# A change to a kernel

A Trainium2 kernel in raw Bass. Each change is traced through the code before it is run; then its result is given, and at the end why.

## The inputs

The reference program's inputs, by name, type and shape:

~~~text
L0_attn_x: float32 [4, 512, 256]
L0_attn_Wq: float32 [256, 256]
L0_attn_Wk: float32 [256, 16]
L0_attn_Wv: float32 [256, 16]
L0_attn_Wo: float32 [256, 256]
L0_ffn_gate_w: float32 [8, 256]
L0_ffn_gate_bias: float32 [8]
L0_ffn_shared_gw: float32 [704, 256]
L0_ffn_shared_dw: float32 [256, 352]
L0_ffn_up_w: float32 [8, 352, 256]
L0_ffn_down_w: float32 [8, 256, 176]
L1_attn_in_proj_w: float32 [1280, 256]
L1_attn_dt_in_proj_w: float32 [128, 256]
L1_attn_dt_proj_w: float32 [512, 128]
L1_attn_dt_proj_b: float32 [512]
L1_attn_conv_w: float32 [512, 4]
L1_attn_conv_b: float32 [512]
L1_attn_A_log: float32 [512, 16]
L1_attn_D: float32 [512]
L1_attn_out_proj_w: float32 [256, 512]
L1_ffn_gate_w: float32 [64, 256]
L1_ffn_gu_w: float32 [64, 128, 256]
L1_ffn_dp_w: float32 [64, 256, 64]
L1_ffn_sh_gate_w: float32 [64, 256]
L1_ffn_sh_up_w: float32 [64, 256]
L1_ffn_sh_down_w: float32 [256, 64]
L1_ffn_sh_gate1_w: float32 [1, 256]
~~~

## The kernel

This version passes the check below. Parts that the changes do not touch are left out, as marked.

~~~python
from contextlib import ExitStack
import concourse.bass as bass
from concourse import mybir
P = 128
ALU = mybir.AluOpType
ACT = mybir.ActivationFunctionType
AX = mybir.AxisListType
F32 = mybir.dt.float32
F32R = mybir.dt.float32r
BF16 = mybir.dt.bfloat16
U32 = mybir.dt.uint32
NEG = -1.0e30
TAKEN = -3.0e38
RING = 2
WSLOTS = 4
LEAD = 2
DECAYS = 4
def split_rows(tile, rows, expert_rows, experts):
    lo, hi = tile * P, tile * P + P
    cut = next((e * expert_rows for e in range(1, experts + 1) if lo < e * expert_rows < hi), lo + 64)
    return [(0, cut - lo, min(lo // expert_rows, experts)), (cut - lo, P, min(cut // expert_rows, experts))]
def macaron_kernel(nc, a, out):
    NBATCH, SEQ, C = a["L0_attn_x"].shape
    KT = C // P
    NT = SEQ // P
    T = NBATCH * SEQ
    EPS = 1e-5
    HEADS = C // a["L0_attn_Wk"].shape[1]
    HD = a["L0_attn_Wk"].shape[1]
    SCALE = float(HD) ** -0.5
    HPT = P // HD
    E0, G0ROWS, _ = a["L0_ffn_up_w"].shape
    H0 = G0ROWS // 2
    HS = a["L0_ffn_shared_dw"].shape[1]
# ... lines 35 to 39 left out
    PAIRS = E1 // 2
    TILES1 = PAIRS + 1
    R0, R1 = E0 + 1, E1 + 1
    DI, NST = a["L1_attn_A_log"].shape
    DXB = 128
    XH = DXB // NST
    REP = DI // DXB
    JT = DI // P
    OZ, OX, OB, OC = 0, DI, 2 * DI, 2 * DI + DXB
    WIN = OC + DI
    TAPS = a["L1_attn_conv_w"].shape[1]
    REC = 2 * KT * P + C
    assert (SEQ, C, KT, NT, HD, NST, JT, REP, H1, TOP0) == (512, 256, 2, 4, 16, 16, 4, 4, 64, 2)
    with ExitStack() as ctx:
        def sb(name, shape, dt=F32):
            return ctx.enter_context(nc.sbuf_tensor(name, shape, dt))
        def sem(name):
            return ctx.enter_context(nc.semaphore(name))
        wrec0 = nc.dram_tensor("wrec0", (TILES0, P, 2 * REC), F32, kind="Internal").ap()
        wrec1 = nc.dram_tensor("wrec1", (TILES1, P, 2 * REC), F32, kind="Internal").ap()
        route_t = nc.dram_tensor("route_t", (R1, T), F32, kind="Internal").ap()
# ... lines 61 to 109 left out
        XPAD = SEQ + TAPS - 1
        ARENA = RING * XPAD + (NBATCH * KT + 6 * RING + DECAYS + 3) * SEQ
        arena = sb("arena", [P, ARENA])
        wts = [sq[:, c, 1, :] for c in range(RING)]
        def region(at, *dims):
            n = 1
            for d in dims:
                n *= d
            names = "abcd"[:len(dims)]
            v = arena[:, at:at + n]
            if len(dims) > 1:
                v = v.rearrange(f"p ({' '.join(names)}) -> p {' '.join(names)}",
                                **{k: d for k, d in zip(names[1:], dims[1:])})
            return v, at + n
# ... lines 124 to 149 left out
        xact, o = region(o, RING, SEQ)
        dt, o = region(o, RING, SEQ)
        sp_e, o = region(o, SEQ)
        sp_1, o = region(o, SEQ)
# ... lines 154 to 166 left out
        ps = ctx.enter_context(nc.psum_tensor("ps", [P, 8, SEQ], F32))
        x_loaded = sem("x_loaded")
        w_loaded = sem("w_loaded")
        small_loaded = sem("small_loaded")
        consts = sem("consts")
        m_turned = sem("m_turned")
        small_ready = sem("small_ready")
        padded = sem("padded")
        attn_out = sem("attn_out")
        out_turned = sem("out_turned")
        m_kept = sem("m_kept")
        a_ready = sem("a_ready")
        stage_loaded = [sem(f"stage_loaded{i}") for i in range(WSLOTS)]
        rec_turned = sem("rec_turned")
        rec_hi = sem("rec_hi")
        rec_lo = sem("rec_lo")
        rec_stored = [sem(f"rec_stored{i}") for i in range(WSLOTS)]
        e_loaded = [sem(f"e_loaded{i}") for i in range(WSLOTS)]
        e_stored = [sem(f"e_stored{i}") for i in range(WSLOTS)]
        e_turned = sem("e_turned")
        e_hi = sem("e_hi")
        e_lo = sem("e_lo")
        mean_ready = sem("mean_ready")
        centred = sem("centred")
        squared = sem("squared")
        var_ready = sem("var_ready")
        log_done = sem("log_done")
        rstd_ready = sem("rstd_ready")
        xn_ready = sem("xn_ready")
        xn_hi = sem("xn_hi")
        xn_lo = sem("xn_lo")
        logits_ready = sem("logits_ready")
        route_dve = sem("route_dve")
        route_exp = sem("route_exp")
        route_ready = sem("route_ready")
        route_turned = sem("route_turned")
        route_kept = sem("route_kept")
        route_stored = sem("route_stored")
        wrec_in = [sem(f"wrec_in{i}") for i in range(WSLOTS)]
        wbc_in = [sem(f"wbc_in{i}") for i in range(RING)]
        gate_ready = sem("gate_ready")
        up_ready = sem("up_ready")
        silu_done = sem("silu_done")
        prod_done = sem("prod_done")
        weighted = sem("weighted")
        hid_hi = sem("hid_hi")
        hid_lo = sem("hid_lo")
        down_done = sem("down_done")
        x_updated = sem("x_updated")
        xn_copied = sem("xn_copied")
        qkv_ready = sem("qkv_ready")
        q_kept = sem("q_kept")
        k_kept = sem("k_kept")
        v_kept = sem("v_kept")
        score_ready = sem("score_ready")
        max_found = sem("max_found")
        negmax = sem("negmax")
        prob_ready = sem("prob_ready")
        prob_turned = sem("prob_turned")
        probT_kept = sem("probT_kept")
        pv_done = sem("pv_done")
        inv_ready = sem("inv_ready")
        o_normed = sem("o_normed")
        o_turned = sem("o_turned")
        o_kept = sem("o_kept")
        b_ready = sem("b_ready")
        b_hi = sem("b_hi")
        b_lo = sem("b_lo")
        dt_in_ready = sem("dt_in_ready")
        dt_in_kept = sem("dt_in_kept")
        bq_in = [sem(f"bq_in{j}") for j in range(JT)]
        proj_ready = sem("proj_ready")
        proj_taken = sem("proj_taken")
        diagonals = sem("diagonals")
        dt_abs = sem("dt_abs")
        dt_exp = sem("dt_exp")
        dt_one = sem("dt_one")
        dt_lost = sem("dt_lost")
        dt_log = sem("dt_log")
        dt_sum = sem("dt_sum")
        dt_done = sem("dt_done")
        dtx_done = sem("dtx_done")
        skip_set = sem("skip_set")
        c_lo = sem("c_lo")
        b_spread = sem("b_spread")
        c_spread = sem("c_spread")
        decay_ready = sem("decay_ready")
        bx_done = sem("bx_done")
        scanned = sem("scanned")
        hc_done = sem("hc_done")
        y_added = sem("y_added")
        y_gated = sem("y_gated")
        y_out = sem("y_out")
        stored = sem("stored")
        past_sp, past_pool, past_pe, past_dve = (sem(f"past_{e}") for e in ("sp", "pool", "pe", "dve"))
        out_kept = sem("out_kept")
        block = ctx.enter_context(nc.Block())
        F0A, ATT, F0B, F1A, SSM, F1B = range(6)
        ROUTED = {F0A: 0, F0B: 1, F1A: 2, F1B: 3}
        TILES = {F0A: TILES0, F0B: TILES0, F1A: TILES1, F1B: TILES1}
        FFNS = [F0A, F0B, F1A, F1B]
        PAIRS_OF = NBATCH // 2
        NCONST = 24
        D0 = 18
        D1 = 15
        def tiles_before(layer, pr):
            return sum(PAIRS_OF * TILES[f] for f in FFNS if f < layer) + pr * TILES[layer]
        def slot_uses(layer, s):
            return len([t for t in range(TILES[layer]) if t % WSLOTS == s])
        def slot_count(layer, pr, s):
            return sum(PAIRS_OF * slot_uses(f, s) for f in FFNS if f < layer) + pr * slot_uses(layer, s)
        def ring_uses(layer, s):
            return len([t for t in range(TILES[layer]) if t % RING == s])
        def ring_count(layer, pr, s):
            return sum(PAIRS_OF * ring_uses(f, s) for f in FFNS if f < layer) + pr * ring_uses(layer, s)
        def dve_route_before(layer, chunk):
            n = 0
            for f in FFNS:
                if f < layer:
                    n = n + NBATCH * (D0 if f in (F0A, F0B) else D1)
            return n + chunk * (D0 if layer in (F0A, F0B) else D1)
        def ROUTED_EXP(layer, chunk):
            return ROUTED[layer] * NBATCH + chunk
        def x_before(layer):
            return KT * NBATCH * layer + (KT * (NBATCH * (JT - 1) + 1) if layer > SSM else 0)
        JOBS = 5
        PROJ_BANK = (4, 5, 4, 5, 4)
        PARTS = (1, KT, TAPS, KT, KT)
        JOB_NAMES = ("dt", "x", "conv", "C", "z")
        PE_AT = {"dt": 0, "x": 1, "put": 3, "conv": 5, "C": 10, "z": 13}
        ACT_AT = {"skip": 2, "dt": 3, "x": 5, "log": 7, "conv": 12, "C": 12, "z": 14}
        POOL_AT = {"dtx": 13}
        DVE_AT = {"add": 5, "one": 6, "sum": 8, "done": 9, "C": 12}
        STEPS = JT * NST
        NPREP = TILES0 + 1
        EPB = PAIRS // NBATCH
        def weight_pieces(g):
            if g == TILES0:
                return [(0, H1, a["L1_ffn_sh_gate_w"], a["L1_ffn_sh_up_w"], a["L1_ffn_sh_down_w"])]
            found, r, end = [], g * P, min(g * P + P, ROWS0)
            up, down = a["L0_ffn_up_w"], a["L0_ffn_down_w"]
            shared, sdown = a["L0_ffn_shared_gw"], a["L0_ffn_shared_dw"]
            while r < end:
                e = min(r // H0, E0)
                i = r - e * H0
                m = min((H0 if e < E0 else HS) - i, end - r)
                if e < E0:
                    w = up[e, i:i + m, :], up[e, H0 + i:H0 + i + m, :], down[e, :, i:i + m]
                else:
                    w = shared[HS + i:HS + i + m, :], shared[i:i + m, :], sdown[:, i:i + m]
                found.append((r - g * P, r - g * P + m, *w))
                r += m
            return found
        def padding(g):
            return {TILES0 - 1: ROWS0 - P * (TILES0 - 1), NPREP - 1: H1}.get(g, P)
        def stage_count(g):
            return 48 * sum(len(weight_pieces(x)) for x in range(g % WSLOTS, g + 1, WSLOTS))
        @block.sync
        def _(sp):
            xr = a["L0_attn_x"].rearrange("b (t p) c -> p (b t) c", p=P)
            sp.dma_start(xnat[:, :].rearrange("p (t c) -> p t c", c=C), xr[:, 0:8, :]).then_inc(x_loaded, 16)
            sp.dma_start(xnat2[:, :].rearrange("p (t c) -> p t c", c=C), xr[:, 8:16, :]).then_inc(x_loaded, 16)
            sp.dma_start(st_in, a["L1_attn_in_proj_w"].rearrange("(r p) c -> p r c", p=P)).then_inc(w_loaded, 16)
            sp.dma_start(st_dtin, a["L1_attn_dt_in_proj_w"]).then_inc(w_loaded, 16)
            sp.dma_start(st_dt, a["L1_attn_dt_proj_w"].rearrange("(j p) c -> p j c", p=P)).then_inc(w_loaded, 16)
            sp.dma_start(st_out, a["L1_attn_out_proj_w"].rearrange("(k p) c -> p k c", p=P)).then_inc(w_loaded, 16)
            sp.dma_start(st_g0[0:E0, :], a["L0_ffn_gate_w"]).then_inc(w_loaded, 16)
            sp.dma_start(st_g1[0:E1, :], a["L1_ffn_gate_w"]).then_inc(w_loaded, 16)
            sp.dma_start(st_g1[E1:R1, :], a["L1_ffn_sh_gate1_w"]).then_inc(w_loaded, 16)
            def store_record(g):
                sp.wait_ge(rec_lo, g + 1 + RING)
                dst = wrec0[g] if g < TILES0 else wrec1[PAIRS]
                sp.dma_start(dst, wslot[:, g % WSLOTS, :, :].rearrange("p h w -> p (h w)").bitcast(F32)
                             ).then_inc(rec_stored[g % WSLOTS], 16)
            for g in range(NPREP):
                s = g % WSLOTS
                if g >= WSLOTS:
                    sp.wait_ge(rec_turned, g - WSLOTS + 1)
                for first, end, gate, up, down in weight_pieces(g):
                    dst = stage[:, s, 2, :].rearrange("p (k r) -> p k r", k=KT)[:, :, first:end]
                    sp.dma_start(stage[first:end, s, 0, :], gate).then_inc(stage_loaded[s], 16)
                    sp.dma_start(stage[first:end, s, 1, :], up).then_inc(stage_loaded[s], 16)
                    sp.dma_start(dst, down.rearrange("(k p) r -> p k r", p=P)).then_inc(stage_loaded[s], 16)
                if g >= WSLOTS:
                    store_record(g - WSLOTS)
            for g in range(NPREP - WSLOTS, NPREP):
                store_record(g)
            for s in range(WSLOTS):
                sp.wait_ge(rec_stored[s], 16 * len(range(s, NPREP, WSLOTS)))
            sp.sem_inc(route_stored, 16 * RING)
            for s in range(WSLOTS):
                sp.sem_inc(e_stored[s], 16)
            def route_out(layer, c, chunk, routed):
                sp.wait_ge(route_kept, routed + 1)
                sp.sem_inc(past_sp, 1)
                rows = R0 if layer in (F0A, F0B) else R1
                sp.dma_start(route_t.rearrange("r (b s) -> r b s", s=SEQ)[0:rows, chunk, :],
                             wts[c][0:rows, :]).then_inc(route_stored, 16)
            def load_record(layer, t, s, g):
                src = wrec0 if layer in (F0A, F0B) else wrec1
                sp.wait_ge(down_done, 2 * (g - WSLOTS + 1) + RING)
                sp.sem_inc(past_sp, 1)
                sp.dma_start(wslot[:, s, :, :].rearrange("p h w -> p (h w)").bitcast(F32), src[bass.ds(t, 1), :, :].rearrange("t p w -> (t p) w")).then_inc(wrec_in[s], 16)
            def load_routing(pr, r, g, pieces):
                sp.wait_ge(weighted, 2 * (g - RING + 1) + RING)
                sp.sem_inc(past_sp, 1)
                for lo, hi, row in pieces:
                    src = route_t.rearrange("r (q s) -> r q s", s=SEQ)[bass.ds(row, 1), bass.ds(2 * pr, 2), :]
                    sp.dma_start(wbc[lo:hi, r, :, :], src.broadcast_to([hi - lo, 2, SEQ])).then_inc(wbc_in[r], 16)
            def ffn(layer):
                n = TILES[layer]
                with sp.Fori(0, PAIRS_OF) as pr:
                    base = tiles_before(layer, pr)
                    sp.wait_ge(down_done, 2 * base + RING)
                    sp.sem_inc(past_sp, 1)
                    for t in range(WSLOTS):
                        src = wrec0 if layer in (F0A, F0B) else wrec1
                        sp.dma_start(wslot[:, t, :, :].rearrange("p h w -> p (h w)").bitcast(F32), src[t]).then_inc(wrec_in[t], 16)
                    for c in range(2):
                        route_out(layer, c, 2 * pr + c, ROUTED[layer] * NBATCH + 2 * pr + c)
                    sp.wait_ge(route_stored, 16 * (ROUTED[layer] * NBATCH + 2 * pr) + 32 + 16 * RING)
                    sp.sem_inc(past_sp, 1)
                    if layer in (F0A, F0B):
                        for t in range(n):
                            load_routing(pr, t % RING, base + t, split_rows(t, ROWS0, H0, E0))
                            if WSLOTS <= t + LEAD < n:
                                load_record(layer, t + LEAD, (t + LEAD) % WSLOTS, base + t + LEAD)
                    else:
                        rows = [(2 * t, 2 * t + 1) if t < PAIRS else (E1, E1) for t in range(n)]
                        first, turns = WSLOTS - LEAD, PAIRS // WSLOTS - 1
                        for t in range(first):
                            load_routing(pr, t % RING, base + t, [(0, H1, rows[t][0]), (H1, P, rows[t][1])])
                        with sp.Fori(0, turns) as i:
                            for u in range(WSLOTS):
                                t = WSLOTS * i + first + u
                                load_routing(pr, (first + u) % RING, base + t, [(0, H1, 2 * t), (H1, P, 2 * t + 1)])
                                load_record(layer, t + LEAD, u, base + t + LEAD)
                        for t in range(WSLOTS * turns + first, n):
                            load_routing(pr, t % RING, base + t, [(0, H1, rows[t][0]), (H1, P, rows[t][1])])
                            if t + LEAD < n:
                                load_record(layer, t + LEAD, (t + LEAD) % WSLOTS, base + t + LEAD)
            def expert_records():
                gu, dp = a["L1_ffn_gu_w"], a["L1_ffn_dp_w"]
                sp.wait_ge(xn_ready, KT * NBATCH * (ATT + 1))
                with sp.Fori(0, PAIRS // WSLOTS) as h:
                    for u in range(WSLOTS):
                        E = WSLOTS * h + u
                        sp.wait_ge(e_turned, E + 1)
                        sp.sem_inc(past_sp, 1)
                        for q in range(2):
                            e = bass.ds(2 * E + q, 1)
                            rows = slice(q * H1, q * H1 + H1)
                            sp.dma_start(estage[u][rows, 0, :], gu[e, 0:H1, :].rearrange("e i c -> (e i) c")).then_inc(e_loaded[u], 16)
                            sp.dma_start(estage[u][rows, 1, :], gu[e, H1:2 * H1, :].rearrange("e i c -> (e i) c")).then_inc(e_loaded[u], 16)
                            sp.dma_start(estage[u][:, 2, :].rearrange("p (k r) -> p k r", k=KT)[:, :, rows],
                                         dp[e, :, :].rearrange("e (k p) r -> p (e k) r", p=P)).then_inc(e_loaded[u], 16)
                    for u in range(WSLOTS):
                        E = WSLOTS * h + u
                        sp.wait_ge(e_lo, E + 2)
                        sp.sem_inc(past_sp, 1)
                        sp.dma_start(wrec1[bass.ds(E, 1), :, :].rearrange("t p w -> (t p) w"),
# ... lines 428 to 431 left out
                def move_b(b, j):
                    rows = slice(2 * NST * j, 2 * NST * (j + 1))
                    sp.dma_start(bqh[:, j, :].bitcast(F32), bh_all[rows, b, :].bitcast(F32)).then_inc(bq_in[j], 16)
                    sp.dma_start(bql[:, j, :].bitcast(F32), bl_all[rows, b, :].bitcast(F32)).then_inc(bq_in[j], 16)
# ... lines 436 to 488 left out
        TURNED = turned_groups()
        NX = NBATCH * KT
        def turned_after(g):
            per = -(-len(TURNED) // NPREP)
            return list(enumerate(TURNED))[per * g:per * g + per]
        UNITS = []
# ... lines 495 to 498 left out
        NU = len(UNITS)
        PER_PAIR = NU // EPB
        @block.gpsimd
        def _(pool):
            done = [0]
            def link(ins):
                done[0] += 1
                ins.then_inc(consts, 1)
                pool.wait_ge(consts, done[0])
# ... lines 508 to 549 left out
            def weigh(q, c, r):
                pool.wait_ge(prod_done, q + 1 + RING)
                pool.wait_ge(hid_lo, q + 1)
                pool.tensor_tensor(iw[:, c, :], prod[:, c, :], wbc[:, r, c, :], ALU.mult).then_inc(weighted, 1)
            def tile(layer, pr, t, r, nth, base):
                pool.wait_ge(wbc_in[r], 32 * (ring_count(layer, pr, r) + nth + 1))
                for c in range(2):
                    weigh(2 * (base + t) + c, c, r)
            def ffn(layer):
                n = TILES[layer]
                with pool.Fori(0, PAIRS_OF) as pr:
                    base = tiles_before(layer, pr)
                    with pool.Fori(0, n // RING) as i:
                        for u in range(RING):
                            tile(layer, pr, RING * i + u, u, i, base)
                    for t in range(n // RING * RING, n):
                        tile(layer, pr, t, t % RING, t // RING, base)
            def ssm():
                def times_x(N, r):
                    pool.wait_ge(proj_taken, JOBS * N + 3 + RING)
                    pool.wait_ge(dt_done, N + 1)
                    pool.tensor_tensor(dtx[:, r, :], dt[:, r, :], xact[:, r, :], ALU.mult).then_inc(dtx_done, 1)
                times_x(0, 0)
                with pool.Fori(0, NBATCH) as b:
# ... lines 574 to 585 left out
            def attention():
                pool.wait_ge(xn_ready, KT * NBATCH * (ATT + 1))
                pool.tensor_copy(xn[:, 0, :, :], xns[:, 0, :, :]).then_inc(xn_copied, 1)
                with pool.Fori(0, NBATCH - 1) as b:
                    pool.wait_ge(qkv_ready, 4 * b + 4)
                    pool.sem_inc(past_pool, 1)
                    pool.tensor_copy(xn[:, 0, :, :], xns[:, b + 1, :, :]).then_inc(xn_copied, 1)
# ... lines 593 to 599 left out
        def _(pe):
# ... lines 601 to 629 left out
            def product(bank, pairs, start=True, stop=True):
                for n, (w, v) in enumerate(pairs):
                    last = pe.matmul(bank, w, v, start=start and n == 0, stop=stop and n == len(pairs) - 1)
                return last
            def normalise(layer, b, c, x_count):
                R = layer * NBATCH + b
                pe.wait_ge(x_updated, x_count + 1)
                product(ps[:, 4 + c, :], [(ones[:], xT[:, k, b, :]) for k in range(KT)]).then_inc(mean_ready, 1)
                return R
            def variance(R, c):
                pe.wait_ge(squared, R + 1)
                product(ps[:, 6 + c, :], [(ones[:], sq[:, c, k, :]) for k in range(KT)]).then_inc(var_ready, 1)
            def normalise_all(layer):
                for b in range(0, NBATCH, 2):
                    if b:
                        pe.wait_ge(centred, KT * (layer * NBATCH + b))
                    Rs = [normalise(layer, b + c, c, x_before(layer)) for c in range(2)]
                    if b:
                        pe.wait_ge(log_done, layer * NBATCH + b)
                    for c in range(2):
                        variance(Rs[c], c)
            def route(layer, R, c, routed):
                gw, E = (gw0, E0) if layer in (F0A, F0B) else (gw1, R1)
                pe.wait_ge(xn_ready, KT * (R + 1))
                for i in range(NT):
                    last = product(ps[:, 2 + c, i * E:i * E + E],
                                   [(xn[:, c, k, i * P:i * P + P], gw[:, k, :]) for k in range(KT)])
                last.then_inc(logits_ready, 1)
            def route_turn(layer, c, routed):
                rows = R0 if layer in (F0A, F0B) else R1
                pe.wait_ge(route_ready, routed + 2)
                for i in range(NT):
                    last = pe.transpose(ps[0:rows, c, i * P:i * P + P], wr[:, i, 0:rows], ident[:])
                last.then_inc(route_turned, 1)
            def gate_up(q, c, s):
                pe.wait_ge(silu_done, q + 1)
                for w, bank, free, ready in ((0, 4 + c, silu_done, gate_ready), (1, 6 + c, prod_done, up_ready)):
                    if w:
                        pe.wait_ge(prod_done, q + 1)
                    pairs = []
                    for k in range(KT):
                        at = slice((2 * k + w) * P, (2 * k + w + 1) * P)
                        pairs += [(wslot[:, s, 0, at], xnh[:, c, k, :]), (wslot[:, s, 0, at], xnl[:, c, k, :]),
                                  (wslot[:, s, 1, at], xnh[:, c, k, :])]
                    product(ps[:, bank, :], pairs).then_inc(ready, 1)
            def down(q, c, s, start=False, stop=False):
                pe.wait_ge(hid_lo, q + 1 + RING)
                for k in range(KT):
                    at = slice(2 * KT * P + k * P, 2 * KT * P + k * P + P)
                    for n, (w, v) in enumerate(((wslot[:, s, 0, at], iwh[:, c, :]), (wslot[:, s, 0, at], iwl[:, c, :]),
                                                (wslot[:, s, 1, at], iwh[:, c, :]))):
                        last = pe.matmul(ps[:, 2 * c + k, :], w, v, start=start and n == 0, stop=stop and n == 2,
                                         skip_group_check=True)
                last.then_inc(down_done, 1)
# ... lines 684 to 694 left out
                    def both(t, s, sprev, nth):
                        pe.wait_ge(wrec_in[s], 16 * (slot_count(layer, pr, s) + nth + 1))
                        for c in range(2):
                            down(2 * (base + t) - 2 + c, c, sprev)
                            gate_up(2 * (base + t) + c, c, s)
# ... lines 700 to 720 left out
                        down(2 * (base + n) - 2 + c, c, (n - 1) % WSLOTS, stop=True)
            def attention():
                normalise_all(ATT)
                pe.wait_ge(centred, KT * NBATCH * (ATT + 1))
                pe.wait_ge(log_done, NBATCH * (ATT + 1))
                with pe.Fori(0, NBATCH) as b:
                    pe.wait_ge(xn_copied, b + 1)
                    product(ps[:, 2, :], [(wk[:, k, :, :].rearrange("p m d -> p (m d)"), xn[:, 0, k, :]) for k in range(KT)]).then_inc(qkv_ready, 1)
                    pe.wait_ge(e_lo, EPB * b + 1)
                    for m in range(KT):
                        product(ps[:, m, :], [(wq[:, k, m * P:m * P + P], xn[:, 0, k, :]) for k in range(KT)]).then_inc(qkv_ready, 1)
                    for i in range(NT):
                        last = product(ps[:, 3, i * HD:i * HD + HD],
                                       [(xn[:, 0, k, i * P:i * P + P], wv[:, k, :]) for k in range(KT)])
                    last.then_inc(qkv_ready, 1)
                    pe.wait_ge(q_kept, KT * (b + 1))
                    pe.wait_ge(k_kept, HPT * (b + 1))
                    pe.wait_ge(v_kept, b + 1)
                    def scores(u):
                        U = NU * b + u
                        pe.wait_ge(prob_ready, U + 1)
                        for i, h, at, n in UNITS[u]:
                            pe.matmul(ps[:, 4 + u % RING, at * P:(at + n) * P], qT[:, h // HPT, i * P:i * P + P],
                                      kpad[:, h % HPT, 0:n * P], start=True, stop=False)
                            last = pe.matmul(ps[:, 4 + u % RING, (at + n - 1) * P:(at + n) * P], identb[:], maskb[:],
                                             start=False, stop=True)
                        last.then_inc(score_ready, 1)
                    def turn(u):
                        U = NU * b + u
                        pe.wait_ge(prob_ready, U + 1 + RING)
                        pe.wait_ge(probT_kept, U + 1)
                        for m in range(NT):
                            last = pe.transpose(ps[:, 6 + u % RING, m * P:m * P + P], prob[:, u % RING, m * P:m * P + P], ident[:])
                        last.then_inc(prob_turned, 1)
                    def values(u):
                        U = NU * b + u
                        pe.wait_ge(probT_kept, U + 1 + RING)
                        for i, h, at, n in UNITS[u]:
                            col = (i % 2) * C + h * HD
                            last = product(ps[:, 2 + i // 2, col:col + HD],
                                           [(probT[:, u % RING, (at + m) * P:(at + m + 1) * P], vt[:, m, :]) for m in range(n)])
                        last.then_inc(pv_done, 1)
                    def turn_experts(i):
                        s = i % WSLOTS
                        pe.wait_ge(e_loaded[s], 96 * (EPB // WSLOTS * b + i // WSLOTS) + 96)
                        pe.wait_ge(e_lo, EPB * b + i + 1)
                        for w in range(2):
                            for k in range(KT):
                                pe.transpose(ps[:, 0, (2 * k + w) * P:(2 * k + w + 1) * P], estage[s][:, w, k * P:k * P + P], ident[:])
                        for k in range(KT):
                            last = pe.transpose(ps[:, 1, k * P:k * P + P], estage[s][:, 2, k * P:k * P + P], ident[:])
                        last.then_inc(e_turned, 1)
                    for u in range(NU + 3):
                        if u < NU:
                            scores(u)
                        if u < NU and u % PER_PAIR == 1:
                            turn_experts(u // PER_PAIR)
                        if 2 <= u < NU + 2:
                            turn(u - 2)
                        if u >= 3:
                            values(u - 3)
                    pe.wait_ge(o_normed, 2 * (b + 1))
                    for m in range(KT):
                        for i in range(NT):
                            last = pe.transpose(ps[:, 4 + m, i * P:i * P + P], osb[:, i, m * P:m * P + P], ident[:])
                        last.then_inc(o_turned, 1)
                    pe.wait_ge(o_kept, KT * (b + 1))
                    for k in range(KT):
                        last = product(ps[:, 6 + k, :], [(wo[:, m, k * P:k * P + P], oT[:, m, :]) for m in range(KT)])
                    last.then_inc(attn_out, 1)
            def ssm():
                normalise_all(SSM)
                for b in range(NBATCH):
                    if b >= 2:
                        pe.wait_ge(b_lo, b - 1)
                        pe.wait_ge(dt_in_kept, b - 1)
                    pe.wait_ge(xn_ready, KT * (SSM * NBATCH + b + 1))
                    product(ps[:, (2 * b) % 4, :], [(w_in[:, k, OB:OB + P], xns[:, b, k, :]) for k in range(KT)]).then_inc(b_ready, 1)
                    product(ps[:, (2 * b + 1) % 4, :], [(w_dtin[:, k, :], xns[:, b, k, :]) for k in range(KT)]).then_inc(dt_in_ready, 1)
                def project(N, m, b, j, part):
                    if part == 0:
                        pe.wait_ge(proj_taken, JOBS * N + max(m, 1) + 1)
                        if m == 0:
                            pe.wait_ge(dt_in_kept, NBATCH)
                        if m == 2:
                            pe.wait_ge(proj_taken, JOBS * N + 2 + RING)
                        pe.sem_inc(past_pe, 1)
                    if m == 0:
                        w, v = w_dt[:, j * P:(j + 1) * P], dt_in[:, b, :]
                    elif m == 2:
                        w, v = convd[:, TAPS * j + part, :], xpad[:, j % RING, part:part + SEQ]
                    else:
                        at = {1: OX, 3: OC, 4: OZ}[m] + j * P
                        w, v = w_in[:, part, at:at + P], xns[:, b, part, :]
                    last = pe.matmul(ps[:, PROJ_BANK[m], :], w, v, start=part == 0, stop=part == PARTS[m] - 1,
                                     skip_group_check=True)
                    if part == PARTS[m] - 1:
                        last.then_inc(proj_ready, 1)
                def put_out(J, j, k):
                    if k == 0:
                        pe.wait_ge(y_gated, J + 1)
                        pe.wait_ge(x_updated, x_before(SSM) + KT * J + 1)
                    pe.matmul(ps[:, 6 + k, :], w_out[:, (j - 1) % JT, k * P:k * P + P], xact[:, (j - 1) % RING, :]).then_inc(y_out, 1)
                pe.wait_ge(diagonals, JT * TAPS)
                pe.wait_ge(centred, KT * NBATCH * (SSM + 1))
                pe.wait_ge(log_done, NBATCH * (SSM + 1))
                for m in range(JOBS):
                    for part in range(PARTS[m]):
                        project(0, m, 0, 0, part)
                pe.wait_ge(b_lo, NBATCH)
                with pe.Fori(0, NBATCH) as b:
                    after = (b + 1) % NBATCH
                    for j in range(JT):
                        J = JT * b + j
                        ahead = (J + 1, b, j + 1) if j < JT - 1 else (J + 1, after, 0)
                        pe.wait_ge(bq_in[j], 32 * b + 32)
                        pe.wait_ge(c_lo, J + 1)
                        for n in range(NST):
                            s = STEPS * b + NST * j + n
                            pe.wait_ge(bx_done, s + 1)
                            product(ps[:, n % RING, :], [(sel_b[:, n, :], bqh[:, j, :]), (sel_b[:, n, :], bql[:, j, :])]).then_inc(b_spread, 1)
                            pe.wait_ge(hc_done, s + 1)
                            product(ps[:, 2 + n % RING, :], [(sel_c[:, n, :], iwh[:, j % RING, :]), (sel_c[:, n, :], iwl[:, j % RING, :])]).then_inc(c_spread, 1)
                            for m, name in enumerate(JOB_NAMES):
                                if 0 <= n - PE_AT[name] < PARTS[m]:
                                    project(ahead[0], m, ahead[1], ahead[2], n - PE_AT[name])
                            if 0 <= n - PE_AT["put"] < KT:
                                put_out(J, j, n - PE_AT["put"])
                for k in range(KT):
                    put_out(NBATCH * JT, 0, k)
            pe.wait_ge(consts, NCONST)
            pe.wait_ge(small_ready, 3)
            pe.wait_ge(m_kept, len(TURNED))
            pe.wait_ge(rec_lo, NPREP + RING)
            pe.wait_ge(small_loaded, 160)
            ffn(F0A)
            attention()
            ffn(F0B)
            ffn(F1A)
            ssm()
            ffn(F1B)
            pe.wait_ge(x_updated, x_before(6) + 1)
            for g in range(8):
                if g >= RING:
                    pe.wait_ge(out_kept, g - RING + 1)
                for i in range(2):
                    t = 2 * g + i
                    for k in range(KT):
                        last = pe.transpose(ps[:, g % RING, i * C + k * P:i * C + k * P + P],
                                            xT[:, k, t // NT, (t % NT) * P:(t % NT + 1) * P], ident[:])
                last.then_inc(out_turned, 1)
        @block.scalar
        def _(act):
            with nc.allow_non_contiguous_dma(reason="columns of 512 parameters, once"):
                act.dma_start(bias0[:], a["L0_ffn_gate_bias"].rearrange("(o e) -> o e", o=1).broadcast_to([P, E0])).then_inc(small_loaded, 16)
                act.dma_start(conv_w[:], a["L1_attn_conv_w"].rearrange("(j p) k -> p j k", p=P)).then_inc(small_loaded, 16)
                act.dma_start(conv_b[:], a["L1_attn_conv_b"].rearrange("(j p) -> p j", p=P)).then_inc(small_loaded, 16)
                act.dma_start(dt_b[:], a["L1_attn_dt_proj_b"].rearrange("(j p) -> p j", p=P)).then_inc(small_loaded, 16)
                act.dma_start(d_skip[:], a["L1_attn_D"].rearrange("(j p) -> p j", p=P)).then_inc(small_loaded, 16)
                act.dma_start(a_neg[:], a["L1_attn_A_log"].rearrange("(j p) n -> p j n", p=P)).then_inc(small_loaded, 16)
                act.dma_start(wq[:], a["L0_attn_Wq"].rearrange("(k p) n -> p k n", p=P)).then_inc(small_loaded, 16)
                act.dma_start(wo[:], a["L0_attn_Wo"].rearrange("(k p) n -> p k n", p=P)).then_inc(small_loaded, 16)
                act.dma_start(wk[:, :, 0, :], a["L0_attn_Wk"].rearrange("(k p) n -> p k n", p=P)).then_inc(small_loaded, 16)
                act.dma_start(wv[:], a["L0_attn_Wv"].rearrange("(k p) n -> p k n", p=P)).then_inc(small_loaded, 16)
            act.wait_ge(small_loaded, 160)
            act.activation(a_neg[:], a_neg[:], ACT.Exp).then_inc(a_ready, 1)
            for g in range(NPREP):
                s, bank = g % WSLOTS, 2 * (g % RING)
                act.wait_ge(rec_turned, g + 1)
                if g >= WSLOTS:
                    act.wait_ge(rec_stored[s], 16 * (g // WSLOTS))
                act.activation(wslot[:, s, 0, :], ps[:, bank:bank + 2, :].rearrange("p k s -> p (k s)")[:, 0:REC],
                               ACT.Copy).then_inc(rec_hi, 1)
            act.sem_inc(silu_done, RING)
            act.sem_inc(proj_taken, RING)
            act.sem_inc(prob_ready, RING)
            def spread(layer, b, cs, into=None):
                R = [layer * NBATCH + b + c for c in cs]
                for c in cs:
                    act.wait_ge(centred, KT * (R[c] + 1))
                    act.activation(sq[:, c, :, :], xn[:, c, :, :] if into is None else into[c], ACT.Square).then_inc(squared, 1)
                for c in cs:
                    act.wait_ge(var_ready, R[c] + 1)
                    act.activation(sq[:, c, 0, :], ps[:, 6 + c, :], ACT.Ln, bias=epsc[:, 0:1]).then_inc(log_done, 1)
                for c in cs:
                    act.wait_ge(log_done, R[c] + 1)
                    act.activation(sq[:, c, 0, :], sq[:, c, 0, :], ACT.Exp, scale=-0.5).then_inc(rstd_ready, 1)
                return R
            def spread_all(layer):
                for b in range(0, NBATCH, 2):
                    if b:
                        act.wait_ge(xn_ready, KT * (layer * NBATCH + b))
                    spread(layer, b, (0, 1), [xns[:, b + c, :, :] for c in range(2)])
            def silu(q, c):
                act.wait_ge(gate_ready, q + 1)
                act.wait_ge(prod_done, q + 1)
                act.activation(gact[:, c, :], ps[:, 4 + c, :], ACT.Silu).then_inc(silu_done, 1)
            def hidden_hi(q, c):
                act.wait_ge(weighted, q + 1 + RING)
                act.wait_ge(down_done, q + 1)
                act.activation(iwh[:, c, :], iw[:, c, :], ACT.Copy).then_inc(hid_hi, 1)
            def ffn(layer):
                n = TILES[layer]
                with act.Fori(0, PAIRS_OF) as pr:
                    base = tiles_before(layer, pr)
                    R = spread(layer, 2 * pr, (0, 1))
                    for c in range(2):
                        act.wait_ge(xn_ready, KT * (R[c] + 1))
                        act.activation(xnh[:, c, :, :], xn[:, c, :, :], ACT.Copy).then_inc(xn_hi, 1)
                    for c in range(2):
                        routed = ROUTED[layer] * NBATCH + 2 * pr + c
                        if layer in (F0A, F0B):
                            act.wait_ge(logits_ready, routed + 1)
                            act.wait_ge(route_ready, routed + 1)
                            act.activation(ex[:, :, 0:E0], ps[:, 2 + c, 0:NT * E0].rearrange("p (i e) -> p i e", i=NT),
                                           ACT.Exp, scale=-1.0).then_inc(route_exp, 1)
                        else:
                            act.wait_ge(route_dve, dve_route_before(layer, 2 * pr + c) + 11)
                            act.activation(ex[:, :, 0:E1], ex[:, :, 0:E1], ACT.Exp)
                            act.activation(ex[:, :, E1:R1], lg[:, :, E1:R1], ACT.Exp, scale=-1.0).then_inc(route_exp, 1)
                    for c in range(2):
                        routed = ROUTED[layer] * NBATCH + 2 * pr + c
                        rows = R0 if layer in (F0A, F0B) else R1
                        act.wait_ge(route_turned, routed + 2)
                        act.wait_ge(route_stored, 16 * routed + 16)
                        act.activation(wts[c][0:rows, :], ps[0:rows, c, :], ACT.Copy).then_inc(route_kept, 1)
                    act.activation(tiny[:, 0:1], epsc[:, 0:1], ACT.Silu)
                    with act.Fori(0, n) as t:
                        for c in range(2):
                            silu(2 * (base + t) + c, c)
                            hidden_hi(2 * (base + t) + c, c)
            def attention():
                spread_all(ATT)
                with act.Fori(0, NBATCH) as b:
                    for m in range(KT):
                        act.wait_ge(qkv_ready, 4 * b + m + 2)
                        act.activation(qT[:, m, :], ps[:, m, :], ACT.Copy).then_inc(q_kept, 1)
                    act.wait_ge(qkv_ready, 4 * (b + 1))
                    act.activation(vt[:, :, :], ps[:, 3, 0:NT * HD].rearrange("p (i d) -> p i d", i=NT), ACT.Copy).then_inc(v_kept, 1)
                    act.wait_ge(inv_ready, b + 1)
                    for u in range(NU):
                        U, r = NU * b + u, u % RING
                        act.wait_ge(negmax, U + 1)
                        act.wait_ge(prob_turned, U + 1)
                        for p, (i, h, at, n) in enumerate(UNITS[u]):
                            last = act.activation(prob[:, r, at * P:(at + n) * P], ps[:, 4 + r, at * P:(at + n) * P], ACT.Exp,
                                                  bias=nb[:, r, p:p + 1], scale=SCALE, accum_out=psums[:, i, h:h + 1])
                        last.then_inc(prob_ready, 1)
                        if u % PER_PAIR == 2:
                            i = u // PER_PAIR
                            act.wait_ge(e_turned, EPB * b + i + 1 + WSLOTS)
                            act.wait_ge(e_stored[i % WSLOTS], 16 * (EPB // WSLOTS * b + i // WSLOTS) + 16)
                            act.activation(wslot[:, i % WSLOTS, 0, :], ps[:, 0:2, :].rearrange("p k s -> p (k s)")[:, 0:REC],
                                           ACT.Copy).then_inc(e_hi, 1)
                    for m in range(KT):
                        act.wait_ge(o_turned, KT * b + m + 1)
                        act.activation(oT[:, m, :], ps[:, 4 + m, :], ACT.Copy).then_inc(o_kept, 1)
            def ssm():
                spread_all(SSM)
                for b in range(NBATCH):
                    act.wait_ge(b_ready, b + 1)
# ... lines 982 to 984 left out
                def take(N, m, r, j, ring):
                    act.wait_ge(proj_ready, JOBS * N + m + 1)
                    bank = ps[:, PROJ_BANK[m], :]
                    if m == 0:
                        act.activation(dt[:, r, :], bank, ACT.Identity, bias=dt_b[:, j:j + 1]).then_inc(proj_taken, 1)
                    elif m == 1:
                        if ring:
                            act.wait_ge(bx_done, NST * (N - 1) + RING)
                        act.activation(xpad[:, r, TAPS - 1:XPAD], bank, ACT.Copy).then_inc(proj_taken, 1)
                    elif m == 2:
                        if ring:
                            act.wait_ge(y_out, KT * N)
                        act.activation(xact[:, r, :], bank, ACT.Silu, bias=conv_b[:, j:j + 1]).then_inc(proj_taken, 1)
                    elif m == 3:
                        if ring:
                            act.wait_ge(c_spread, NST * (N - 1) + RING)
                        act.activation(iwh[:, r, :], bank, ACT.Copy).then_inc(proj_taken, 1)
                    else:
                        if ring:
                            act.wait_ge(y_gated, N)
                        act.activation(zg[:, r, :], bank, ACT.Silu).then_inc(proj_taken, 1)
                def exp_abs(N, r, ring):
                    act.wait_ge(proj_taken, JOBS * N + 1 + RING)
                    if ring:
                        act.wait_ge(dt_done, N)
                    act.activation(sp_e, dt[:, r, :], ACT.Abs).then_inc(dt_abs, 1)
                    act.wait_ge(dt_abs, N + 1)
                    act.activation(sp_e, sp_e, ACT.Exp, scale=-1.0).then_inc(dt_exp, 1)
                def log_one(N):
                    act.wait_ge(dt_one, N + 1)
                    act.activation(sp_l, sp_1, ACT.Ln).then_inc(dt_log, 1)
                for m in range(JOBS):
                    take(0, m, 0, 0, False)
                exp_abs(0, 0, False)
                log_one(0)
                act.activation(tiny[:, 1:2], epsc[:, 0:1], ACT.Exp)
                with act.Fori(0, NBATCH) as b:
                    for j in range(JT):
# ... lines 1023 to 1025 left out
                        for n in range(NST):
                            s = STEPS * b + NST * j + n
                            act.wait_ge(scanned, s + 1)
                            act.activation(da[:, n % DECAYS, :], dt[:, r, :], ACT.Exp, scale=a_neg[:, j, n:n + 1]).then_inc(decay_ready, 1)
                            if n == ACT_AT["skip"]:
                                act.wait_ge(dtx_done, J + 1)
                                act.activation(xact[:, r, :], xact[:, r, :], ACT.Copy, scale=d_skip[:, j:j + 1]).then_inc(skip_set, 1)
                            if n == ACT_AT["dt"]:
                                take(N, 0, rn, jn, True)
                                exp_abs(N, rn, True)
                            if n == ACT_AT["x"]:
                                take(N, 1, rn, jn, True)
                            if n == ACT_AT["log"]:
                                log_one(N)
                            if n == ACT_AT["conv"]:
                                take(N, 2, rn, jn, True)
                            if n == ACT_AT["C"]:
                                take(N, 3, rn, jn, True)
                            if n == ACT_AT["z"]:
                                take(N, 4, rn, jn, True)
            ffn(F0A)
# ... lines 1047 to 1052 left out
        def _(dve):
# ... lines 1054 to 1079 left out
            def centre(layer, b, cs, into=None):
                for c in cs:
                    dve.wait_ge(mean_ready, layer * NBATCH + b + c + 1)
                    for k in range(KT):
                        v = xn[:, c, k, :] if into is None else into[c][:, k, :]
                        dve.tensor_tensor(v, xT[:, k, b + c, :], ps[:, 4 + c, :], ALU.subtract).then_inc(centred, 1)
            def scale(layer, b, cs, into=None):
                for c in cs:
                    dve.wait_ge(rstd_ready, layer * NBATCH + b + c + 1)
                    for k in range(KT):
                        v = xn[:, c, k, :] if into is None else into[c][:, k, :]
                        dve.tensor_tensor(v, v, sq[:, c, 0, :], ALU.mult).then_inc(xn_ready, 1)
            def normalise_all(layer):
                for b in range(0, NBATCH, 2):
                    into = [xns[:, b + c, :, :] for c in range(2)]
                    centre(layer, b, (0, 1), into)
                    scale(layer, b, (0, 1), into)
            def route(layer, chunk, c):
# ... lines 1098 to 1100 left out
                def link(ins):
                    done[0] += 1
                    ins.then_inc(route_dve, 1)
                    return ins
                def after():
                    dve.wait_ge(route_dve, start + done[0])
                dve.wait_ge(logits_ready, routed + 1)
                if layer in (F0A, F0B):
                    E = E0
# ... lines 1110 to 1134 left out
                else:
                    E = E1
# ... lines 1137 to 1165 left out
            def multiply(q, c):
                dve.wait_ge(up_ready, q + 1)
                dve.wait_ge(silu_done, q + 1 + RING)
                dve.wait_ge(weighted, q + 1)
                dve.tensor_tensor(prod[:, c, :], gact[:, c, :], ps[:, 6 + c, :], ALU.mult).then_inc(prod_done, 1)
            def hidden_lo(q, c):
                dve.wait_ge(hid_hi, q + 1)
                dve.wait_ge(down_done, q + 1)
                dve.tensor_tensor(iwl[:, c, :], iw[:, c, :], iwh[:, c, :], ALU.subtract).then_inc(hid_lo, 1)
# ... lines 1175 to 1196 left out
            def attention():
                normalise_all(ATT)
                with dve.Fori(0, NBATCH) as b:
# ... lines 1200 to 1202 left out
                    for u in range(NU + 2):
                        U, r = NU * b + u, u % RING
                        if u < NU:
                            dve.wait_ge(score_ready, U + 1)
                            S = ps[:, 4 + r, :]
# ... lines 1208 to 1244 left out
            def ssm():
# ... lines 1246 to 1255 left out
                def split_c(N, r):
                    dve.wait_ge(proj_taken, JOBS * N + 4 + RING)
                    dve.tensor_tensor(iwl[:, r, :], ps[:, 5, :], iwh[:, r, :], ALU.subtract).then_inc(c_lo, 1)
                def one_plus(N):
                    dve.wait_ge(dt_exp, N + 1)
                    dve.tensor_scalar(sp_1, sp_e, 1.0, None, ALU.add).then_inc(dt_one, 1)
                    dve.wait_ge(dt_one, N + 1)
                    dve.scalar_tensor_tensor(sp_e, sp_1, -1.0, sp_e, ALU.add, ALU.subtract).then_inc(dt_lost, 1)
                def softplus_sum(N, r):
                    dve.wait_ge(dt_log, N + 1)
                    dve.scalar_tensor_tensor(dt[:, r, :], dt[:, r, :], 0.0, sp_l, ALU.max, ALU.add).then_inc(dt_sum, 1)
                def softplus_done(N, r):
                    dve.wait_ge(dt_sum, N + 1)
                    dve.wait_ge(dt_lost, N + 1)
                    dve.tensor_tensor(dt[:, r, :], dt[:, r, :], sp_e, ALU.subtract).then_inc(dt_done, 1)
                def add_out(J, b):
                    for k in range(KT):
                        x = xT[:, k, b, :]
                        dve.wait_ge(y_out, KT * J + k + 1)
                        dve.wait_ge(x_updated, x_before(SSM) + KT * J + 1)
                        dve.tensor_tensor(x, ps[:, 6 + k, :], x, ALU.add).then_inc(x_updated, 1)
# ... lines 1277 to 1284 left out
                        def read_out(n):
                            s = STEPS * b + NST * j + n
                            dve.wait_ge(scanned, s + 1 + DECAYS)
                            dve.wait_ge(c_spread, s + 1 + RING)
                            dve.wait_ge(y_added, s + 1)
                            dve.tensor_tensor(hc[:, n % RING, :], hst[:, n % RING, :], ps[:, 2 + n % RING, :], ALU.mult).then_inc(hc_done, 1)
# ... lines 1291 to 1323 left out
def kernel(**inputs):
# ... lines 1325 to 1329 left out
    for name, value in inputs.items():
        v = np.ascontiguousarray(value)
        arrays[f"in_{name}"] = v
        aps[name] = nc.dram_tensor(f"in_{name}", v.shape, mybir.dt.from_np(v.dtype), kind="ExternalInput").ap()
    out = nc.dram_tensor("out", inputs["L0_attn_x"].shape, F32, kind="ExternalOutput").ap()
# ... lines 1335 to 1338 left out
~~~

## The check

Each version is built for the chip and then run in the instruction-level simulator with its race detector on. The run must end, and the outputs must be finite and agree with the reference within bounds. A version can fail by a data race, a semaphore race, a deadlock, NaN or inf, wrong values, a read of memory that it has not written, or a refusal by the build. The simulator fills memory that was never written with NaN and refuses most reads of bytes that still belong to an earlier tile. The race detector takes semaphore waits and drains, with what follows from them, as order. Queue order serves between TensorE's matmuls and transposes, except in the row-tile case below; on another engine it does not order a compute instruction's write after an earlier compute instruction's read, whatever the distance. It also counts as data races, when nothing orders them, two engines on one PSUM bank and 32-partition quadrant, reads included; two matmuls from different row tiles of one tiling mode into one bank and quadrant; and two Pool instructions in which different Q7 cores both read or both write the same 16 partitions, the cores being counted from each operand's start partition. A wait on an engine's compute instruction covers its earlier compute instructions. Most reads of SBUF or PSUM bytes last written under another tensor's name are refused, padding included.

## Change 1, to the kernel above

~~~diff
--- before.py
+++ after.py
@@ -294,7 +294,7 @@
         PARTS = (1, KT, TAPS, KT, KT)
         JOB_NAMES = ("dt", "x", "conv", "C", "z")
         PE_AT = {"dt": 0, "x": 1, "put": 3, "conv": 5, "C": 10, "z": 13}
-        ACT_AT = {"skip": 2, "dt": 3, "x": 5, "log": 7, "conv": 12, "C": 12, "z": 14}
+        ACT_AT = {"skip": 2, "dt": 3, "x": 5, "log": 7, "conv": 12, "C": 12, "z": 15}
         POOL_AT = {"dtx": 13}
         DVE_AT = {"add": 5, "one": 6, "sum": 8, "done": 9, "C": 12}
         STEPS = JT * NST
@@ -848,6 +848,7 @@
                                 put_out(J, j, n - PE_AT["put"])
                 for k in range(KT):
                     put_out(NBATCH * JT, 0, k)
+                pe.wait_ge(proj_taken, JOBS * (NBATCH * JT + 1) + RING)
             pe.wait_ge(consts, NCONST)
             pe.wait_ge(small_ready, 3)
             pe.wait_ge(m_kept, len(TURNED))
~~~

### Trace

1. Hunk 1: `ACT_AT["z"]` goes from 14 to 15. ScalarE's `take(N, 4, ...)` in `ssm` moves one trip later. It reads PSUM bank `PROJ_BANK[4]` = 4, writes `zg[:, r, :]`, waits on `proj_ready` and `y_gated`, and increments `proj_taken`. Hunk 2: at the end of PE's `ssm`, after the final `put_out`, PE waits on `proj_taken` for `JOBS * (NBATCH * JT + 1) + RING`. No shape, region or tag changes.

2. Hunk 1, producer. `PE_AT["z"]` is 13 and `PARTS[4]` is 2, so PE issues z part 0 at n=13 and part 1 at n=14; the latter does `last.then_inc(proj_ready, 1)`. ScalarE runs `act.wait_ge(proj_ready, JOBS * N + m + 1)`: for N=1, 10; for N=16, 85. Five jobs per N give exactly 5N+5 at that point, still in the order dt, x, conv, C, z (n = 3, 5, 12, 12, 15). The count order on `proj_taken` is unchanged.

3. Does bank 4 get overwritten while z is still unread? Its next writer is dt of the following N, at n=0 of the next j. There `pe.wait_ge(proj_taken, JOBS * N + max(m, 1) + 1)` for N=2 asks for 12. ScalarE supplies RING=2 at the start, 5 before the loop, and 5 for N=1: 12 only once z of N=1 is taken. For N=9 it asks for 47 = 2+45. The wait names z's own increment, so inside the loop the bank is held.

4. Can the later take close a cycle? At n=15 ScalarE first issues the decay, behind `act.wait_ge(scanned, s + 1)`; `read_out` waiting for `s + 1 + DECAYS` puts this at a scan four steps back, n=11. Then z waits for PE's n=14 trip, which needs `hc_done, s + 1`; the matching `c_spread, s + 1 + RING` and ring-of-two use put that two steps back, n=12. Decays 12 to 15 are already issued before z now, which is looser than before. PE's n=0 dt wait of the next j comes after its n=15 trip and does not feed z. The initial credits of `scanned` and `hc_done` are in left-out lines, but the move only places z after one more decay. No cycle shows.

5. `zg` reuse: `take` waits `act.wait_ge(y_gated, N)` before overwriting. `put_out` uses `y_gated, J + 1` for the output of group J-1, so N=J+1 means group J-1 gated, the last user of that ring slot. This gating precedes `put_out` at n=3 of the same group, so n=15 is not early. As for the reader, the gating lines are left out; group J's z is taken at n=15 of group J-1, ahead of every decay of group J in the ScalarE stream. Scans of group J wait on those decays, and a wait on an engine's compute instruction covers its earlier compute instructions.

6. Does anything depend on z preceding decay 15? In the last trip, b=3, j=3, N=16, `after` is 0: a wrap-around z is projected and taken with no consumer. With z at 14, decay 15 stood after it, so scan 15, the final gating, `y_out` and `x_updated` covered it. At 15 it comes after the last decay, and that chain no longer covers it. F1B's `normalise` writes `ps[:, 4 + c, :]`, bank 4 for c=0, behind only `pe.wait_ge(x_updated, x_count + 1)`. On PSUM the Trainium skill treats an unsynchronised TensorE write against a ScalarE read in one bank and quadrant as a collision error. This gap exists unless hunk 2 fills it.

7. Hunk 2, value. `xr` splits into 16 tiles with NT=4, so NBATCH=4; JT=4, JOBS=5. The wait is 5*17+2 = 87. Total increments are 2 + 5 + 16*5 = 87, so the wait requires the very last take, z of N=16, and no surplus can meet it. It stands after the Fori and the last `put_out`, before `ffn(F1B)` in the PE stream. The mean matmul into bank 4 is therefore ordered after ScalarE's read.

8. Can 87 be unreachable? Last z needs `proj_ready` 85, issued by PE at n=14 well before, and `y_gated` 16, already required by `put_out` at J=15 (n=3). PE waits for nothing that needs its own later work.

9. Does the last z write to `zg` meet F1B through shared arena bytes? The region table is partly left out. F1B's DVE `centre` waits `mean_ready`; ScalarE's `spread` waits `centred`; `xnh`, `gact` and Pool's `iw` follow from these. All descend from PE's mean matmul, now behind 87. SP's early `wslot` loads wait only `down_done`, before and after alike, and `wslot` is not a target of z; its overlap with `zg` is not shown, and its loads gained no link to z.

10. Forecast: the riskiest access is the last ScalarE read of bank 4 against F1B's mean matmul, closed by `pe.wait_ge(proj_taken, JOBS * (NBATCH * JT + 1) + RING)` at exactly 87. In-loop reuse is closed by the dt wait. No fault found; a pass is expected.

Verdict before the run: it passes the check (chance of passing: 91 in 100).

### Result

The version passed the check.

## Why change 1 passed

A near version failed with a data race:

~~~text
PsumBankConflict: PSUM bank conflict (core 0): PE WRITE(ps) and the earlier Activation READ(ps) both use PSUM bank 4, partitions 0-31, and nothing orders them: the earlier instruction is Activation instruction #1345 and engine PE is only synchronized with Activation instructions through #1344.
Prior Instruction I-8861 : ACT Activation wait:S[y_gated]>=R[Activation_tmp_8676] out=[dt.float32@arena_set:[[14854, 128], [1, 512]]] in=[dt.float32@ps_set+2048:[[4096, 128], [1, 512]], 0, 1, 0] func=ActivationFunctionType.Silu  update:S[proj_taken]++1
[cut]
~~~

From that version to this one:

~~~diff
--- before.py
+++ after.py
@@ -849,4 +849,5 @@
                 for k in range(KT):
                     put_out(NBATCH * JT, 0, k)
+                pe.wait_ge(proj_taken, JOBS * (NBATCH * JT + 1) + RING)
             pe.wait_ge(consts, NCONST)
             pe.wait_ge(small_ready, 3)
~~~

The weak place is the last z take, N=16, the wrap-around projection. At n=15 ScalarE issues it after the decay of the same trip. Scan 15, the final gating, `y_out` and `x_updated` reach back only to that decay, so F1B's `pe.wait_ge(x_updated, x_count + 1)` no longer implies that ScalarE has read bank 4. `normalise` then writes `ps[:, 4 + c, :]`.

The added `pe.wait_ge(proj_taken, JOBS * (NBATCH * JT + 1) + RING)` closes this. It asks for 5·17+2 = 87, which equals every increment: 2 + 5 + 16·5. It therefore names the z take itself.

The near version lacks that line. Its message shows an Activation Silu that waits on `y_gated`, reads PSUM bank 4 and updates `proj_taken`, which is the z take. It is #1345, with PE synchronized only through #1344, likely the decay just before it. The PE instruction is not shown; it is likely F1B's mean matmul.

The rule is in the message and on the skill's PSUM page: two engines on one bank and quadrant must be ordered, reads included. With z at 14, decay 15 stood after the take and carried that order.

On a chip. No chip run of this version is shown, and a pass in the simulator leaves that open.

The trace in hindsight. The forecast was right. Step 6 decided it, by finding that the last take falls behind decay 15; step 7 counted the wait that restores the order. Recounted: 12 for N=2, 47 for N=9, `proj_ready` 85, `y_gated` 16, and 87 all agree with the code.



Steps 4 and 5 leaned on left-out lines for the initial credits and the gating; step 9 did so for the arena layout. Step 6's word that PE stood "behind only" `x_updated` relied on partly omitted `ffn` lines, and the near version's message bears it out. The pass settles the cycle doubt in step 4 and, for this check, the overlap doubt in step 9.

To carry over. When a PSUM read moves past the instruction whose result later waits count, check the loop's last trip, where no next trip re-waits on the read. Confirm that a wait for the full count of that read's own semaphore, or another wait or drain that covers the read, stands before the next engine writes the bank.
